# A change to a kernel

A Trainium2 kernel in raw Bass. Each change is traced through the code before it is run; then its result is given, and at the end why.

## The inputs

The reference program's inputs, by name, type and shape:

~~~text
x: float32 [8, 512, 512]
ctx_1024: float32 [8, 512, 512]
mask_BxSxS2_fk0: float32 [8, 512, 512]
L0_xattn_weights: float32 [512, 512]
L0_xattn_bias: float32 [512]
L0_ffn_weight_q: int8 [512, 512]
L0_ffn_weight_scale: float32 [512]
L0_ffn_bias: float32 [512]
~~~

## The kernel

This version passes the check below. Parts that the changes do not touch are left out, as marked.

~~~python
from contextlib import ExitStack
import concourse.bass as bass
from concourse import mybir
F32 = mybir.dt.float32
F32R = mybir.dt.float32r
BF16 = mybir.dt.bfloat16
I8 = mybir.dt.int8
I32 = mybir.dt.int32
ALU = mybir.AluOpType
ACT = mybir.ActivationFunctionType
AX_X = mybir.AxisListType.X
P = 128
D = 512
NT = D // P
BLOCK = 32
QUADS = P // BLOCK
BATCHES = 8
ROWS = 512
TILES = BATCHES * ROWS // P
PER_BATCH = ROWS // P
SCORE_DIV = 0.72
LN_EPS = 1e-5
QUANT_EPS = 1e-6
QMAX = 127.0
ROUND_MAGIC = 1.5 * 2.0 ** 23
BODY = 2 * PER_BATCH
PHASE = PER_BATCH
HEAD = -PER_BATCH
LOOP_FIRST = PER_BATCH
LOOPS = (TILES - 2 * PER_BATCH) // BODY
TAIL = LOOP_FIRST + LOOPS * BODY
TAIL_STEPS = PER_BATCH + 2
FILLS = 9
WARM_UPS = 7
BETWEEN = 3
LAST_WARM_UPS = 8
BY_PE_ROWS = 2
SUMS_FROM = PER_BATCH + 1
START_GAP = 96
BY_PE = TAIL - 2
LAST = TILES - 1
HALF = D // 2
def exists(base, n):
    return not isinstance(base, int) or 0 <= base + n < TILES
def last_batch(base):
    return isinstance(base, int) and base == TAIL
def in_loop(base):
    return not isinstance(base, int)
def steady(base, d):
    return not isinstance(base, int) or 0 < base + d < TAIL
def slot(n, ring):
    return (PHASE + n) % ring
def wait_count(eng, sem, base, n):
    if isinstance(base, int):
        if base + n > 0:
            eng.wait_ge(sem, base + n)
    else:
        assert LOOP_FIRST + n > 0
        eng.wait_ge(sem, base + n)
def wait_dma(eng, sems, base, n):
    ring = len(sems)
    uses = (PHASE + n) // ring + 1
    eng.wait_ge(sems[slot(n, ring)], base * (16 // ring) + (16 * uses - PHASE * (16 // ring)))
def wait_pair(eng, sems, base, n):
    uses = (PHASE + n) // 4
    eng.wait_ge(sems[slot(n, 4) // 2], base * (4 * QUADS) + (16 * uses - 4 * PHASE) * QUADS)
def wait_blocks(eng, sems, base, n):
    eng.wait_ge(sems[slot(n, 2)], base * (8 * QUADS) + 8 * QUADS * (n - n % 2))
def wait_rows(eng, sem, base, n):
    stored = n + 1 - BY_PE_ROWS
    if isinstance(base, int):
        if base + stored > 0:
            eng.wait_ge(sem, 16 * (base + stored))
    else:
        assert LOOP_FIRST + stored > 0
        eng.wait_ge(sem, base * 16 + 16 * stored)
def run_steps(eng, step, tail_steps=TAIL_STEPS):
    for d in range(PER_BATCH, BODY):
        step(HEAD, d)
    with eng.Fori(0, LOOPS) as pair:
        base = eng.snap(pair * BODY + LOOP_FIRST)
        for d in range(BODY):
            step(base, d)
    for d in range(tail_steps):
        step(TAIL, d)
def xattn_ffn_kernel(nc, x, ctx_rows, mask, weights, attn_bias, weight_q, weight_scale, ffn_bias, out):
    x_rows = x.rearrange("b s d -> (b s) d")
    ctx_flat = ctx_rows.rearrange("b s d -> (b s) d")
    mask_rows = mask.rearrange("b q k -> (b q) k")
    out_rows = out.rearrange("b s d -> (b s) d")
    norm_rows = nc.dram_tensor("norm_rows", [TILES * P, D], F32, kind="Internal").ap()
    with ExitStack() as stack:
        def sb(name, shape, dt=F32):
            return stack.enter_context(nc.sbuf_tensor(name, shape, dt))
        def bank(name):
            return stack.enter_context(nc.psum_tensor(name, [P, D], F32))
        def sem(name):
            return stack.enter_context(nc.semaphore(name))
        def sems(name, n):
            return [sem(f"{name}{i}") for i in range(n)]
        start_gap = sb("start_gap", [P, START_GAP])
        w_hi = sb("w_hi", [P, NT, D], F32R)
        w_lo = sb("w_lo", [P, NT, D], F32R)
        ct_hi = sb("ct_hi", [P, 2, NT, ROWS], F32R)
        ct_lo = sb("ct_lo", [P, 2, NT, ROWS], F32R)
        vw_hi = sb("vw_hi", [P, 2, PER_BATCH, D], F32R)
        vw_lo = sb("vw_lo", [P, 2, PER_BATCH, D], F32R)
# ... lines 108 to 136 left out
        mask_in = sb("mask_in", [P, 4, D])
        x_norm = sb("x_norm", [P, 2, D])
        probs = sb("probs", [P, 2, D])
        x1 = sb("x1", [P, 2, D])
# ... lines 141 to 145 left out
        ffn_out = sb("ffn_out", [P, 2, D])
        out_tile = sb("out_tile", [P, 2, D])
        stats1 = sb("stats1", [P, 4, 6])
        meanvar1 = sb("meanvar1", [P, 4, 2])
# ... lines 150 to 182 left out
        last_ffn_banks = [ps_attn, ps_xt]
        x_loaded = sems("x_loaded", 8)
        x_blocks_loaded = sems("x_blocks_loaded", 2)
        ctx_loaded = sems("ctx_loaded", 2)
        mask_loaded = sems("mask_loaded", 4)
        out_stored = sems("out_stored", 2)
        last_stored = sem("last_stored")
        first_ctx_loaded = sems("first_ctx_loaded", PER_BATCH)
        w_loaded = sems("w_loaded", NT)
        attn_bias_loaded = sem("attn_bias_loaded")
        wq_loaded = sem("wq_loaded")
# ... lines 194 to 197 left out
        identity_ready = sem("identity_ready")
        identity16_ready = sem("identity16_ready")
        w_hi_ready = sem("w_hi_ready")
        w_lo_ready = sem("w_lo_ready")
        ones_r_ready = sem("ones_r_ready")
        bias_terms_ready = sem("bias_terms_ready")
        bias_hi_ready = sem("bias_hi_ready")
        bias_lo_ready = sem("bias_lo_ready")
        bias_w_done = sem("bias_w_done")
        bias_w_ready = sem("bias_w_ready")
        wq_rows_ready = sem("wq_rows_ready")
        wq_turned = sem("wq_turned")
        scores_done = sem("scores_done")
        first_xt_done = sem("first_xt_done")
        first_ct_done = sem("first_ct_done")
        ct_raw_ready = sem("ct_raw_ready")
        vw_done = sem("vw_done")
        pt_done = sem("pt_done")
        attn_done = sem("attn_done")
        ut_done = sem("ut_done")
        ffn_done = sem("ffn_done")
        stats1_ready = sem("stats1_ready")
        meanvar1_ready = sem("meanvar1_ready")
        scaled1_ready = sem("scaled1_ready")
        x_sum_ready = sem("x_sum_ready")
        neg_mean_ready = sem("neg_mean_ready")
        x_squares_ready = sem("x_squares_ready")
        var_eps1_ready = sem("var_eps1_ready")
        rstd1_ready = sem("rstd1_ready")
        norm1_ready = sem("norm1_ready")
        x_norm_ready = sem("x_norm_ready")
        norm_rows_stored = sem("norm_rows_stored")
        xt_raw_ready = sem("xt_raw_ready")
        xt_hi_ready = sem("xt_hi_ready")
        xt_lo_ready = sem("xt_lo_ready")
        ct_hi_ready = sem("ct_hi_ready")
        ct_lo_ready = sem("ct_lo_ready")
        vw_hi_ready = sem("vw_hi_ready")
        vw_lo_ready = sem("vw_lo_ready")
        pt_hi_ready = sem("pt_hi_ready")
        pt_lo_ready = sem("pt_lo_ready")
        neg_max_ready = sem("neg_max_ready")
        exp_ready = sem("exp_ready")
        inv_sum_ready = sem("inv_sum_ready")
        probs_ready = sem("probs_ready")
        x_plus_ready = sem("x_plus_ready")
        x1_ready = sem("x1_ready")
        x1_plus_ready = sem("x1_plus_ready")
        stats2_ready = sem("stats2_ready")
        meanvar2_ready = sem("meanvar2_ready")
        var_eps2_ready = sem("var_eps2_ready")
        rstd2_ready = sem("rstd2_ready")
        x1_neg_ready = sem("x1_neg_ready")
        abs_max_ready = sem("abs_max_ready")
        q_range_ready = sem("q_range_ready")
        inv_range_ready = sem("inv_range_ready")
        x_scale_ready = sem("x_scale_ready")
        neg_gain_ready = sem("neg_gain_ready")
        x1_round_ready = sem("x1_round_ready")
        x1_int_ready = sem("x1_int_ready")
        xq_t_ready = sem("xq_t_ready")
        xq_t_turned = sems("xq_t_turned", 2)
        ffn_out_ready = sem("ffn_out_ready")
        out_ready = sem("out_ready")
        last_attn_done = sem("last_attn_done")
        last_ffn_done = sem("last_ffn_done")
        last_x1_ready = sem("last_x1_ready")
        last_x1_round_ready = sem("last_x1_round_ready")
        last_x1_int_ready = sem("last_x1_int_ready")
        last_stats2_ready = sem("last_stats2_ready")
        last_ffn_out_ready = sem("last_ffn_out_ready")
        last_out_ready = sem("last_out_ready")
        def col(tile, n):
            k = slot(n, 4)
            return tile[:, k:k + 1]
        def summed(base, n):
            return exists(base, n) and (not isinstance(base, int) or base + n >= SUMS_FROM)
        def batch_of(n):
            return slot(n, BODY) // PER_BATCH
        def is_tile(base, n, tile):
            return isinstance(base, int) and base + n == tile
        def ffn_bank(base, n):
            return ps_scores if is_tile(base, n, LAST - 1) else ps_ffn
        def half_of(h):
            return slice(h * HALF, (h + 1) * HALF)
        def flat(ap):
            return ap.rearrange("p t d -> p (t d)")
        block = stack.enter_context(nc.Block())
        @block.sync
        def _(sp):
            def load_x(tile, k):
                sp.dma_start(x_in[:, k, :], x_rows[bass.ds(tile, P), :]).then_inc(x_loaded[k], 16)
            def load_blocks(into, src, row, n, tiles, loaded):
                k = slot(n, 4)
                rows = src[bass.ds(row, tiles * P), :].rearrange("(a i) d -> i a d", i=BLOCK)
                for b in range(QUADS):
                    blocks = into[b * BLOCK:(b + 1) * BLOCK, k:k + tiles, :]
                    sp.dma_start(blocks.rearrange("i t (a c) -> i (t a) c", a=QUADS),
                                 rows[:, :, b * P:(b + 1) * P]).then_inc(loaded[k // 2], 16)
            def store_rows(base, n, row):
                wait_count(sp, x_norm_ready, base, n + 1)
                sp.dma_start(norm_rows[bass.ds(row, P), :], x_norm[:, slot(n, 2), :]).then_inc(norm_rows_stored, 16)
            def load_rows(base, n, row):
                quads = norm_rows[bass.ds(row, P), :].rearrange("(a i) d -> i a d", i=BLOCK)
                wait_rows(sp, norm_rows_stored, base, n)
                for b in range(QUADS):
                    blocks = x_blocks[b * BLOCK:(b + 1) * BLOCK, slot(n, 4), :]
                    sp.dma_start(blocks.rearrange("i (a c) -> i a c", a=QUADS),
                                 quads[:, :, b * P:(b + 1) * P]).then_inc(x_blocks_loaded[slot(n, 2)], 16)
            def load_mask(tile, k):
                sp.dma_start(mask_in[:, k, :], mask_rows[bass.ds(tile, P), :]).then_inc(mask_loaded[k], 16)
            load_x(0, 0)
            for t in range(PER_BATCH):
                sp.dma_start(ctx_in[:, t, :], ctx_flat[t * P:(t + 1) * P, :]).then_inc(first_ctx_loaded[t], 16)
            for t in range(NT):
                sp.dma_start(w_raw[:, t, :], weights.rearrange("(p t) e -> p t e", t=NT)[:, t, :]) \
                    .then_inc(w_loaded[t], 16)
            with nc.allow_non_contiguous_dma(reason="512 bias values, one per partition and chunk"):
                sp.dma_start(attn_bias_col[:, :], attn_bias.rearrange("(p t) -> p t", t=NT)) \
                    .then_inc(attn_bias_loaded, 16)
            load_x(1 * P, 1)
            sp.wait_ge(first_ct_done, 2)
            load_blocks(ctx_in, ctx_flat, PER_BATCH * P, PER_BATCH, 2, ctx_loaded)
            load_mask(0, 0)
            load_x(2 * P, 2)
            sp.dma_start(wq_words[:, :, :], weight_q.rearrange("(t p) i -> p t i", p=P)).then_inc(wq_loaded, 16)
            load_x(3 * P, 3)
            load_mask(1 * P, 1)
            sp.wait_ge(first_ct_done, PER_BATCH)
            load_blocks(ctx_in, ctx_flat, (PER_BATCH + 2) * P, PER_BATCH + 2, 2, ctx_loaded)
            def load_ffn_constants():
                sp.dma_start(ffn_bias_wide[:, :], ffn_bias.rearrange("(a d) -> a d", a=1).to_broadcast([P, D])) \
                    .then_inc(ffn_bias_loaded, 16)
                sp.dma_start(wscale_wide[:, :], weight_scale.rearrange("(a d) -> a d", a=1).to_broadcast([P, D])) \
                    .then_inc(wscale_loaded, 16)
            def step(base, d, row):
                n = d + 4
                if n % 2 == 0 and exists(base, n) and not is_tile(base, n, PER_BATCH) \
                        and not is_tile(base, n, PER_BATCH + 2):
                    wait_count(sp, ct_raw_ready, base, n - 4 + 2 - PER_BATCH)
                    load_blocks(ctx_in, ctx_flat, row + n * P, n, 2, ctx_loaded)
                n = d + 1
                if is_tile(base, n, BY_PE_ROWS):
                    sp.wait_ge(w_lo_ready, NT)
                    sp.wait_ge(bias_terms_ready, NT)
                if exists(base, n) and not is_tile(base, n, 1):
                    load_rows(base, n, row + n * P)
                n = d + 4
                if exists(base, n):
                    wait_count(sp, x1_ready, base, n - 8 + 1)
                    load_x(row + n * P, slot(n, 8))
                n = d + 2
                if exists(base, n):
                    wait_count(sp, probs_ready, base, n - 4 + 1)
                    load_mask(row + n * P, slot(n, 4))
                if is_tile(base, d, 1):
                    load_ffn_constants()
                if is_tile(base, d, 1):
                    sp.wait_ge(wq_rows_ready, 1)
                    for o in range(NT):
                        sp.dma_start_transpose(wq_t[:, :, o * P:(o + 1) * P], wq_rows[:, o, :]) \
                            .then_inc(wq_turned, 16)
                n = d + 2
                if exists(base, n):
                    store_rows(base, n, row + n * P)
                if exists(base, d - 2) and not last_batch(base):
                    wait_count(sp, x1_int_ready, base, d - 2 + 1)
                    wait_count(sp, ffn_done, base, d - 2 - 1)
                    sp.nop(nofuse=True)
                    k = slot(d, 2)
                    sp.dma_start_transpose(xq_t[:, k, :, :], x1_int[:, k, :]).then_inc(xq_t_turned[k], 16)
                n = d - 4
                if is_tile(base, n, LAST):
                    for h in range(2):
                        sp.wait_ge(last_out_ready, h + 1)
                        sp.dma_start(out_rows[LAST * P:TILES * P, half_of(h)], last_out[:, half_of(h)]) \
                            .then_inc(last_stored, 16)
                elif exists(base, n):
                    wait_count(sp, out_ready, base, n + 1)
                    k = slot(n, 2)
                    sp.dma_start(out_rows[bass.ds(row + n * P, P), :], out_tile[:, k, :]) \
                        .then_inc(out_stored[k], 16)
            for d in range(PER_BATCH, BODY):
                step(HEAD, d, HEAD * P)
            with sp.Fori(0, LOOPS) as pair:
                base = sp.snap(pair * BODY + LOOP_FIRST)
                row = sp.snap(pair * (BODY * P) + LOOP_FIRST * P)
                for d in range(BODY):
                    step(base, d, row)
            for d in range(TAIL_STEPS + 2):
                step(TAIL, d, TAIL * P)
            sp.wait_ge(out_stored[0], 16 * (TILES // 2))
            sp.wait_ge(out_stored[1], 16 * (TILES // 2 - 1))
            sp.wait_ge(last_stored, 2 * 16)
        @block.tensor
        def _(pe):
            def warm_up(bank_, products):
                for _ in range(products):
                    nc.tensor.matmul(bank_[:, 0:P], ones[:, :], ones[:, :], start=True, stop=True)
            def transpose4(bank_, src, done, eye=identity):
                for t in range(NT):
                    last = nc.tensor.transpose(bank_[:, t * P:(t + 1) * P], src[:, t * P:(t + 1) * P], eye[:, :])
                last.then_inc(done, 1)
            def product3(bank_, lhs_hi, lhs_lo, rhs_hi, rhs_lo, done, before=None):
                for t in range(NT):
                    if before:
                        before(t)
                    nc.tensor.matmul(bank_, lhs_hi(t), rhs_hi(t), start=(t == 0), stop=False)
                    nc.tensor.matmul(bank_, lhs_hi(t), rhs_lo(t), start=False, stop=False)
                    last = nc.tensor.matmul(bank_, lhs_lo(t), rhs_hi(t), start=False, stop=(t == NT - 1))
                last.then_inc(done, 1)
            def first_scores():
                for h in range(2):
                    def pass_(lhs, rhs, first=False, last=False):
                        for t in range(NT):
                            product = nc.tensor.matmul(ps_scores[:, half_of(h)], lhs[:, 0, t, :],
                                                       rhs[:, 0, t, half_of(h)], start=(first and t == 0),
                                                       stop=(last and t == NT - 1))
                        return product
                    pe.wait_ge(xt_hi_ready, 1)
# ... lines 418 to 424 left out
            def ctx_times_w(base, n, bank_):
                j = slot(n, PER_BATCH)
                half = batch_of(n)
                product3(bank_[:, :], lambda t: ct_hi[:, half, t, j * P:(j + 1) * P],
                         lambda t: ct_lo[:, half, t, j * P:(j + 1) * P],
                         lambda t: w_hi[:, t, :], lambda t: w_lo[:, t, :], vw_done,
                         before=(lambda t: pe.wait_ge(w_lo_ready, t + 1)) if is_tile(base, n, 0) else None)
            def add_bias_terms():
                pe.wait_ge(ones_r_ready, 1)
                pe.wait_ge(bias_lo_ready, 1)
                pe.wait_ge(vw_lo_ready, 2)
                nc.tensor.matmul(ps_attn[:, :], ones_r[:, :], bias_terms_hi[:, :], start=True, stop=False)
                nc.tensor.matmul(ps_attn[:, :], ones_r[:, :], bias_terms_lo[:, :], start=False,
                                 stop=True).then_inc(bias_w_done, 1)
            def turn_row_tile(n, done):
                pe.wait_ge(x_norm_ready, n + 1)
                for i in range(NT):
                    last = nc.tensor.transpose(ps_xt[:, i * P:(i + 1) * P],
                                               x_norm[:, slot(n, 2), :].rearrange("p (c t) -> p t c", t=NT)[:, i, :],
                                               identity[:, :])
                last.then_inc(done, 1)
# ... lines 446 to 459 left out
            def step(base, d):
                if is_tile(base, d, 0):
                    first_scores()
                    for t in range(2):
                        ctx_times_w(base, d + t, first_vw_banks[t])
                elif exists(base, d):
                    k = slot(d, 2)
                    half = batch_of(d)
# ... lines 468 to 473 left out
                def turn_integers(n):
                    if is_tile(base, n, LAST):
                        pe.wait_ge(last_x1_int_ready, 1)
                    else:
                        wait_count(pe, x1_int_ready, base, n + 1)
                    if not is_tile(base, n, BY_PE):
                        pe.wait_ge(xq_t_ready, base + n - BY_PE)
                    transpose4(ps_ut[:, :].bitcast(BF16), x1_int[:, slot(n, 2), :], ut_done, identity16)
                def turn_probs(n):
                    wait_count(pe, probs_ready, base, n + 1)
                    wait_count(pe, pt_lo_ready, base, n)
                    transpose4(ps_pt, probs[:, slot(n, 2), :], pt_done)
                def turn_last_probs(t):
                    if t == NT // 2:
                        turn_probs(LAST - TAIL)
                def attend_last(k1, half1):
                    pe.wait_ge(pt_hi_ready, TILES)
# ... lines 491 to 517 left out
                def feed_forward(n):
                    if last_batch(base):
                        pe.wait_ge(xq_t_ready, base + n + 1 - BY_PE)
                    else:
# ... lines 522 to 524 left out
                    if is_tile(base, n, LAST):
# ... lines 526 to 530 left out
                        return
                    if not is_tile(base, n, LAST - 1):
                        wait_count(pe, ffn_out_ready, base, n)
                    for t in range(NT):
                        last = nc.tensor.matmul(ffn_bank(base, n)[:, :], xq_t[:, slot(n, 2), t, :], wq_t[:, t, :],
                                                start=(t == 0), stop=(t == NT - 1))
                    last.then_inc(ffn_done, 1)
                if last_batch(base):
                    if d > 0 and exists(base, d):
                        feed_forward(d - 3)
                    if exists(base, d - 1):
# ... lines 542 to 554 left out
                else:
                    if exists(base, d - 1):
                        attend(d - 1)
                    if not is_tile(base, d, 0):
                        turn_probs(d)
                    if exists(base, d - 2) and not is_tile(base, d - 2, 0):
                        feed_forward(d - 2)
                if is_tile(base, d, 0):
# ... lines 563 to 567 left out
                if exists(base, d + 4):
                    n = d + 4
                    wait_count(pe, ct_lo_ready, base, n + 1)
                    wait_count(pe, vw_lo_ready, base, n if not is_tile(base, n, PER_BATCH) else d + 1)
                    ctx_times_w(base, n, ps_vw)
                if is_tile(base, d - 2, 0):
                    feed_forward(d - 2)
            run_steps(pe, step)
        @block.scalar
        def _(act):
            def split_ctx(n, whole):
                j = slot(n, PER_BATCH)
                nc.scalar.activation(ct_hi[:, batch_of(n), :, j * P:(j + 1) * P], whole,
                                     ACT.Copy).then_inc(ct_hi_ready, 1)
            def normalise(base, n):
                k = slot(n, 4)
                wait_count(act, norm1_ready, base, n + 1)
                if exists(base, n - 2) and not is_tile(base, n - 2, 0) and not is_tile(base, n - 2, 1):
                    wait_rows(act, norm_rows_stored, base, n - 2)
                nc.scalar.activation(x_norm[:, slot(n, 2), :], x_in[:, slot(n, 8), :], ACT.Identity,
                                     bias=norm1[:, k, 1:2], scale=norm1[:, k, 0:1]).then_inc(x_norm_ready, 1)
            def add_up_x(base, n):
                wait_dma(act, x_loaded, base, n)
                if is_tile(base, n, SUMS_FROM):
                    act.wait_ge(xt_lo_ready, BY_PE_ROWS)
                nc.scalar.activation(ps_xt[:, :], x_in[:, slot(n, 8), :], ACT.Identity,
                                     accum_out=col(x_sum, n)).then_inc(x_sum_ready, 1)
            def add_up_squares(base, n):
                wait_count(act, neg_mean_ready, base, n + 1 - SUMS_FROM)
                nc.scalar.activation(ps_xt[:, :], x_in[:, slot(n, 8), :], ACT.Square,
                                     bias=scaled1[:, slot(n, 4), 0:1], scale=1.0,
                                     accum_out=col(x_squares, n)).then_inc(x_squares_ready, 1)
            def split_x(n, whole):
                nc.scalar.activation(flat(xt_hi[:, slot(n, 2), :, :]), whole, ACT.Copy).then_inc(xt_hi_ready, 1)
            def split_vw(base, n, bank_):
                wait_count(act, vw_done, base, n + 1)
                nc.scalar.activation(vw_hi[:, batch_of(n), slot(n, PER_BATCH), :], bank_[:, :],
                                     ACT.Copy).then_inc(vw_hi_ready, 1)
            act.wait_ge(ones_ready, 1)
            nc.scalar.activation(ones_r[:, :], ones[:, :], ACT.Copy).then_inc(ones_r_ready, 1)
            for t in range(PER_BATCH):
                if t == 1:
                    normalise(HEAD, PER_BATCH)
                if t == PER_BATCH // 2:
                    act.wait_ge(first_xt_done, 1)
                    split_x(PER_BATCH, ps_xt[:, :])
                act.wait_ge(first_ct_done, t + 1)
                split_ctx(PER_BATCH + t, first_ct_banks[t][:, :].rearrange("p (t k) -> p t k", t=NT))
            for t in range(NT):
                act.wait_ge(w_loaded[t], 16)
                nc.scalar.activation(w_hi[:, t, :], w_raw[:, t, :], ACT.Copy).then_inc(w_hi_ready, 1)
            normalise(HEAD, PER_BATCH + 1)
            def step(base, d):
                def clear_integers(n):
                    act.wait_ge(ut_done, base + n + 1 - BY_PE)
                    wait_count(act, ffn_done, base, n - 1)
                    nc.scalar.activation(flat(xq_t[:, slot(n, 2), :, :]), ps_ut[:, :].bitcast(BF16)[:, 0:D],
                                         ACT.Copy).then_inc(xq_t_ready, 1)
                def round_integers(n):
                    wait_count(act, neg_gain_ready, base, n + 1)
                    nc.scalar.activation(x1_round[:, slot(n, 2), :], x1_neg[:, slot(n, 2), :], ACT.Identity,
                                         bias=round_magic[:, 0:1], scale=col(neg_gain, n)).then_inc(x1_round_ready, 1)
                def store_integers(n):
                    wait_count(act, x1_round_ready, base, n + 1)
                    if not isinstance(base, int) or base + n - 2 < BY_PE:
                        if exists(base, n - 2):
                            wait_dma(act, xq_t_turned, base, n - 2)
                    else:
                        act.wait_ge(ut_done, base + n - 1 - BY_PE)
                    nc.scalar.activation(x1_int[:, slot(n, 2), :], x1_round[:, slot(n, 2), :], ACT.Copy,
                                         bias=-ROUND_MAGIC).then_inc(x1_int_ready, 1)
                def split_next_ctx(n):
                    wait_count(act, ct_raw_ready, base, n + 1 - PER_BATCH)
                    split_ctx(n, ct_raw[:, slot(n, 2), :, :])
                if is_tile(base, d, 1):
                    split_next_ctx(d + 5)
                elif exists(base, d + 4) and not is_tile(base, d, 2):
                    split_next_ctx(d + 4)
                if exists(base, d):
                    wait_count(act, neg_max_ready, base, d + 1)
                    nc.scalar.activation(ps_scores[:, :], ps_scores[:, :], ACT.Exp, bias=col(neg_max, d),
                                         scale=1.0, accum_out=col(prob_sum, d)).then_inc(exp_ready, 1)
                if is_tile(base, d, 0):
                    normalise(base, d + 2)
                    for t in range(2):
                        split_vw(base, d + t, first_vw_banks[t])
                    act.wait_ge(bias_terms_ready, NT)
                    nc.scalar.activation(bias_terms_hi[:, :], bias_terms[:, :], ACT.Copy).then_inc(bias_hi_ready, 1)
                    act.wait_ge(first_xt_done, 2)
                    split_x(d + 1, ps_xt[:, :])
                    split_next_ctx(d + 5)
                elif exists(base, d + 1):
                    wait_count(act, xt_raw_ready, base, d + 2 - BY_PE_ROWS)
                    split_x(d + 1, flat(xt_raw[:, slot(d + 1, 2), :, :]))
                if summed(base, d + 4):
                    add_up_x(base, d + 4)
                def centre(n):
                    wait_count(act, meanvar2_ready, base, n + 1)
                    nc.scalar.activation(x1_neg[:, slot(n, 2), :], x1[:, slot(n, 2), :], ACT.Identity,
                                         bias=meanvar2[:, slot(n, 4), 0:1], scale=-1.0).then_inc(x1_neg_ready, 1)
                if is_tile(base, d - 1, LAST):
                    clear_integers(d - 3)
                    centre(d - 1)
                if last_batch(base) and d > 0 and not is_tile(base, d - 2, LAST):
                    round_integers(d - 2)
                    if not is_tile(base, d, LAST):
                        store_integers(d - 2)
                late = last_batch(base) and exists(base, d + 1)
                if last_batch(base) and not exists(base, d):
                    clear_integers(d - 2)
                if exists(base, d):
                    wait_count(act, pt_done, base, d + 1)
                    nc.scalar.activation(flat(pt_hi[:, slot(d, 2), :, :]), ps_pt[:, :],
                                         ACT.Copy).then_inc(pt_hi_ready, 1)
                if is_tile(base, d, LAST):
                    store_integers(d - 2)
                if late:
                    clear_integers(d - 2)
                if is_tile(base, d, 0):
                    for t in range(2, PER_BATCH):
                        split_vw(base, d + t, first_vw_banks[t])
                    act.wait_ge(bias_w_done, 1)
                    nc.scalar.activation(bias_w[:, :], ps_attn[:, :], ACT.Copy).then_inc(bias_w_ready, 1)
                if summed(base, d + 4):
                    add_up_squares(base, d + 4)
                if exists(base, d - 1) and not is_tile(base, d - 1, LAST):
                    centre(d - 1)
                if exists(base, d + 3):
                    normalise(base, d + 3)
                if exists(base, d + 4):
                    split_vw(base, d + 4, ps_vw)
                if exists(base, d - 1) and not last_batch(base):
                    round_integers(d - 1)
                    store_integers(d - 1)
            run_steps(act, step)
        @block.vector
        def _(dve):
            def lo_part(lo, whole, hi, ready):
                nc.vector.tensor_tensor(lo, whole, hi.bitcast(F32), ALU.subtract).then_inc(ready, 1)
            def split_x(base, n, whole):
                wait_count(dve, xt_hi_ready, base, n + 1)
                lo_part(flat(xt_lo[:, slot(n, 2), :, :]), whole, flat(xt_hi[:, slot(n, 2), :, :]), xt_lo_ready)
            def turn_x(base, n):
                wait_blocks(dve, x_blocks_loaded, base, n)
                wait_count(dve, xt_lo_ready, base, n - 1)
                turn_blocks(xt_raw[:, slot(n, 2), :, :], x_blocks[:, slot(n, 4), :], xt_raw_ready)
            def turn_blocks(into, blocks, ready):
                nc.vector.transpose(into.rearrange("p t (a i) -> p t a i", a=QUADS),
                                    blocks.rearrange("p (a j t) -> p t a j", a=QUADS, t=NT)).then_inc(ready, 1)
            def split_first_ctx(t):
                dve.wait_ge(ct_hi_ready, t + 1)
                lo_part(ct_lo[:, batch_of(PER_BATCH + t), :, t * P:(t + 1) * P],
                        first_ct_banks[t][:, :].rearrange("p (t k) -> p t k", t=NT),
                        ct_hi[:, batch_of(PER_BATCH + t), :, t * P:(t + 1) * P], ct_lo_ready)
            def turn_ctx(base, n):
                wait_pair(dve, ctx_loaded, base, n)
                wait_count(dve, ct_lo_ready, base, n - 1)
                turn_blocks(ct_raw[:, slot(n, 2), :, :], ctx_in[:, slot(n, 4), :], ct_raw_ready)
            def split_vw(base, n, bank_):
                j = slot(n, PER_BATCH)
                wait_count(dve, vw_hi_ready, base, n + 1)
                lo_part(vw_lo[:, batch_of(n), j, :], bank_[:, :], vw_hi[:, batch_of(n), j, :], vw_lo_ready)
            def x_statistics(base, n):
                wait_dma(dve, x_loaded, base, n)
                nc.vector.bn_stats(stats1[:, slot(n, 4), :], x_in[:, slot(n, 8), :]).then_inc(stats1_ready, 1)
                wait_count(dve, stats1_ready, base, n + 1)
            def x_mean_var(n):
                nc.vector.bn_aggr(meanvar1[:, slot(n, 4), :], stats1[:, slot(n, 4), :]).then_inc(meanvar1_ready, 1)
# ... lines 736 to 756 left out
            def step(base, d):
                def scale_ffn(n):
                    wait_count(dve, ffn_done, base, n + 1)
                    wait_count(dve, x_scale_ready, base, n + 1)
                    if is_tile(base, n, 0):
                        dve.wait_ge(wscale_loaded, 16)
                    wait_count(dve, out_ready, base, n - 1)
                    nc.vector.scalar_tensor_tensor(out=ffn_out[:, slot(n, 2), :], in0=ffn_bank(base, n)[:, :],
                                                   scalar=col(x_scale, n), in1=wscale_wide[:, :], op0=ALU.mult,
                                                   op1=ALU.mult).then_inc(ffn_out_ready, 1)
                def split_probs(n):
                    wait_count(dve, pt_hi_ready, base, n + 1)
                    lo_part(flat(pt_lo[:, slot(n, 2), :, :]), ps_pt[:, :], flat(pt_hi[:, slot(n, 2), :, :]),
                            pt_lo_ready)
                def largest(n):
                    wait_count(dve, x1_neg_ready, base, n + 1)
                    nc.vector.tensor_reduce(col(abs_max, n), x1_neg[:, slot(n, 2), :], AX_X, ALU.max,
                                            apply_absolute_value=True).then_inc(abs_max_ready, 1)
                def gains(n):
                    wait_count(dve, abs_max_ready, base, n + 1)
                    wait_count(dve, rstd2_ready, base, n + 1)
                    nc.vector.tensor_scalar(col(q_range, n), col(abs_max, n), col(rstd2, n), QUANT_EPS,
                                            ALU.mult, ALU.max).then_inc(q_range_ready, 1)
                    wait_count(dve, q_range_ready, base, n + 1)
                    nc.vector.reciprocal(col(inv_range, n), col(q_range, n)).then_inc(inv_range_ready, 1)
                    nc.vector.tensor_scalar(col(x_scale, n), col(q_range, n), 1.0 / QMAX, None,
                                            ALU.mult).then_inc(x_scale_ready, 1)
                    wait_count(dve, inv_range_ready, base, n + 1)
                    nc.vector.tensor_scalar(col(neg_gain, n), col(inv_range, n), col(rstd2, n), -QMAX,
                                            ALU.mult, ALU.mult).then_inc(neg_gain_ready, 1)
                def quantisation(n):
                    largest(n)
                    gains(n)
                def residual_last(h):
                    n = LAST - TAIL
                    if h == 0:
                        dve.wait_ge(x_plus_ready, TILES)
# ... lines 794 to 803 left out
                def aggregate_last():
                    n = LAST - TAIL
                    dve.wait_ge(last_stats2_ready, 2)
                    nc.vector.bn_aggr(meanvar2[:, slot(n, 4), :],
                                      last_stats2.rearrange("p h s -> p (h s)")).then_inc(meanvar2_ready, 1)
                def round_last():
                    n = LAST - TAIL
                    dve.wait_ge(neg_gain_ready, TILES)
                    nc.vector.tensor_scalar(x1_round[:, slot(n, 2), :], x1_neg[:, slot(n, 2), :], col(neg_gain, n),
                                            ROUND_MAGIC, ALU.mult, ALU.add).then_inc(last_x1_round_ready, 1)
                    dve.wait_ge(last_x1_round_ready, 1)
                    dve.wait_ge(ut_done, TILES - 2 - BY_PE)
                    nc.vector.tensor_scalar(x1_int[:, slot(n, 2), :], x1_round[:, slot(n, 2), :], ROUND_MAGIC, None,
                                            ALU.subtract).then_inc(last_x1_int_ready, 1)
                def finish_last():
                    n = LAST - TAIL
                    dve.wait_ge(x1_plus_ready, TILES)
                    for h in range(2):
                        dve.wait_ge(last_ffn_done, h + 1)
                        nc.vector.scalar_tensor_tensor(out=last_out[:, half_of(h)], in0=last_ffn_banks[h][:, 0:HALF],
                                                       scalar=col(x_scale, n), in1=wscale_wide[:, half_of(h)],
                                                       op0=ALU.mult, op1=ALU.mult).then_inc(last_ffn_out_ready, 1)
                        dve.wait_ge(last_ffn_out_ready, h + 1)
                        nc.vector.tensor_tensor(last_out[:, half_of(h)], last_out[:, half_of(h)],
                                                last_x1_plus[:, half_of(h)], ALU.add).then_inc(last_out_ready, 1)
                def turn_tiles():
                    if exists(base, d + 4) and not is_tile(base, d, 1) and not is_tile(base, d, 2):
                        turn_ctx(base, d + 4)
                    if exists(base, d + 1) and last_batch(base):
                        turn_x(base, d + 1)
                turn_tiles()
# ... lines 835 to 844 left out
                if is_tile(base, d, LAST):
                    gains(d - 2)
                elif is_tile(base, d - 1, LAST):
                    largest(d - 2)
                elif last_batch(base) and d > 0:
                    quantisation(d - 2)
                if is_tile(base, d - 2, LAST):
# ... lines 852 to 863 left out
                if is_tile(base, d, 0):
                    x_mean_var(d + 3)
                if exists(base, d) and not steady(base, d):
                    nc.vector.reciprocal(col(inv_sum, d), col(prob_sum, d)).then_inc(inv_sum_ready, 1)
                if is_tile(base, d, 0):
# ... lines 869 to 873 left out
                    split_x(base, d + 1, ps_xt[:, :])
                elif exists(base, d + 1):
                    split_x(base, d + 1, flat(xt_raw[:, slot(d + 1, 2), :, :]))
                if is_tile(base, d, 1):
                    x_mean_var(d + 3)
                if last_batch(base) and d > 0 and exists(base, d):
                    scale_ffn(d - 3)
                if is_tile(base, d - 1, LAST):
                    residual_last(1)
                    aggregate_last()
                    gains(d - 2)
                elif exists(base, d - 1):
                    n = d - 1
                    if is_tile(base, d, LAST):
# ... lines 888 to 898 left out
                    if steady(base, d):
                        nc.vector.reciprocal(col(inv_sum, d), col(prob_sum, d)).then_inc(inv_sum_ready, 1)
                        nc.vector.bn_aggr(meanvar2[:, slot(n, 4), :],
                                          stats2[:, slot(n, 4), :]).then_inc(meanvar2_ready, 1)
                if exists(base, d - 2) and not last_batch(base) and not is_tile(base, d - 2, 0):
                    scale_ffn(d - 2)
                if exists(base, d - 1) and not is_tile(base, d - 1, LAST) and not steady(base, d):
                    n = d - 1
                    nc.vector.bn_aggr(meanvar2[:, slot(n, 4), :], stats2[:, slot(n, 4), :]).then_inc(meanvar2_ready, 1)
                if exists(base, d) and not is_tile(base, d, LAST):
                    split_probs(d)
                if is_tile(base, d, 0):
                    for t in range(2, PER_BATCH):
                        split_vw(base, d + t, first_vw_banks[t])
                if exists(base, d - 1) and not last_batch(base):
                    quantisation(d - 1)
                if is_tile(base, d, 0):
# ... lines 916 to 924 left out
        def _(pool):
# ... lines 926 to 940 left out
            def norm_factors(base, n):
# ... lines 942 to 953 left out
                wait_count(pool, var_eps1_ready, base, n + 1)
                wait_count(pool, x_norm_ready, base, n - 4 + 1)
                nc.gpsimd.tensor_tensor(norm1[:, k, 0:1], col(var_eps1, n), minus_half[:, :],
                                        ALU.pow).then_inc(rstd1_ready, 1)
# ... lines 958 to 966 left out
            def step(base, d):
                def add_up(n):
                    wait_count(pool, ffn_out_ready, base, n + 1)
                    wait_count(pool, x1_plus_ready, base, n + 1)
                    if not isinstance(base, int) or base + n >= 2:
                        wait_dma(pool, out_stored, base, n - 2)
                    nc.gpsimd.tensor_tensor(out_tile[:, slot(n, 2), :], ffn_out[:, slot(n, 2), :],
                                            x1_plus[:, slot(n, 2), :], ALU.add).then_inc(out_ready, 1)
                def split_next_ctx(n):
                    j = slot(n, PER_BATCH)
                    wait_count(pool, ct_hi_ready, base, n + 1)
                    nc.gpsimd.tensor_tensor(ct_lo[:, batch_of(n), :, j * P:(j + 1) * P], ct_raw[:, slot(n, 2), :, :],
                                            ct_hi[:, batch_of(n), :, j * P:(j + 1) * P].bitcast(F32),
                                            ALU.subtract).then_inc(ct_lo_ready, 1)
                if is_tile(base, d, 1):
                    split_next_ctx(d + 5)
                elif exists(base, d + 4) and not is_tile(base, d, 2):
                    split_next_ctx(d + 4)
                if summed(base, d + 4):
# ... lines 986 to 994 left out
                if exists(base, d):
                    wait_dma(pool, x_loaded, base, d)
                    if is_tile(base, d, 0):
                        pool.wait_ge(bias_w_ready, 1)
                    wait_count(pool, x_norm_ready, base, d + 1)
                    nc.gpsimd.tensor_tensor(x_in[:, slot(d, 8), :], x_in[:, slot(d, 8), :], bias_w[:, :],
                                            ALU.add).then_inc(x_plus_ready, 1)
                if last_batch(base) and d > 0 and exists(base, d):
                    add_up(d - 3)
                if exists(base, d - 1):
# ... lines 1005 to 1019 left out
                    nc.gpsimd.tensor_tensor(into, x1[:, slot(n, 2), :], ffn_bias_wide[:, :],
                                            ALU.add).then_inc(x1_plus_ready, 1)
                if last_batch(base):
                    if is_tile(base, d - 2, LAST):
                        add_up(d - 4)
                        add_up(d - 3)
                elif exists(base, d - 2):
                    add_up(d - 2)
            run_steps(pool, step)
_INS = ['x', 'ctx_1024', 'mask_BxSxS2_fk0', 'L0_xattn_weights', 'L0_xattn_bias', 'L0_ffn_weight_q',
        'L0_ffn_weight_scale', 'L0_ffn_bias']
def kernel(**inputs):
# ... lines 1032 to 1037 left out
    for name in _INS:
# ... lines 1039 to 1042 left out
        args.append(nc.dram_tensor(f"in_{name}_dram", a.shape, _mybir.dt.from_np(a.dtype), kind="ExternalInput").ap())
    shape = arrays["in_x_dram"].shape
    args.append(nc.dram_tensor("out_0_dram", shape, _mybir.dt.from_np(_np.dtype("float32")),
# ... lines 1046 to 1050 left out
~~~

## The check

Each version is built for the chip and then run in the instruction-level simulator with its race detector on. The run must end, and the outputs must be finite and agree with the reference within bounds. A version can fail by a data race, a semaphore race, a deadlock, NaN or inf, wrong values, a read of memory that it has not written, or a refusal by the build. The simulator fills memory that was never written with NaN and refuses most reads of bytes that still belong to an earlier tile.

## Change 1, to the kernel above

~~~diff
--- before.py
+++ after.py
@@ -66,14 +66,13 @@
     eng.wait_ge(sems[slot(n, 4) // 2], base * (4 * QUADS) + (16 * uses - 4 * PHASE) * QUADS)
 def wait_blocks(eng, sems, base, n):
     eng.wait_ge(sems[slot(n, 2)], base * (8 * QUADS) + 8 * QUADS * (n - n % 2))
-def wait_rows(eng, sem, base, n):
-    stored = n + 1 - BY_PE_ROWS
+def wait_rows(eng, sems, base, n):
     if isinstance(base, int):
-        if base + stored > 0:
-            eng.wait_ge(sem, 16 * (base + stored))
+        if base + n >= BY_PE_ROWS:
+            eng.wait_ge(sems[slot(n, 2)], 16 * ((base + n) // 2))
     else:
-        assert LOOP_FIRST + stored > 0
-        eng.wait_ge(sem, base * 16 + 16 * stored)
+        assert LOOP_FIRST + n >= BY_PE_ROWS
+        eng.wait_ge(sems[slot(n, 2)], base * 8 + 16 * (n // 2))
 def run_steps(eng, step, tail_steps=TAIL_STEPS):
     for d in range(PER_BATCH, BODY):
         step(HEAD, d)
@@ -226,7 +225,7 @@
         rstd1_ready = sem("rstd1_ready")
         norm1_ready = sem("norm1_ready")
         x_norm_ready = sem("x_norm_ready")
-        norm_rows_stored = sem("norm_rows_stored")
+        norm_rows_stored = sems("norm_rows_stored", 2)
         xt_raw_ready = sem("xt_raw_ready")
         xt_hi_ready = sem("xt_hi_ready")
         xt_lo_ready = sem("xt_lo_ready")
@@ -294,9 +293,6 @@
                     blocks = into[b * BLOCK:(b + 1) * BLOCK, k:k + tiles, :]
                     sp.dma_start(blocks.rearrange("i t (a c) -> i (t a) c", a=QUADS),
                                  rows[:, :, b * P:(b + 1) * P]).then_inc(loaded[k // 2], 16)
-            def store_rows(base, n, row):
-                wait_count(sp, x_norm_ready, base, n + 1)
-                sp.dma_start(norm_rows[bass.ds(row, P), :], x_norm[:, slot(n, 2), :]).then_inc(norm_rows_stored, 16)
             def load_rows(base, n, row):
                 quads = norm_rows[bass.ds(row, P), :].rearrange("(a i) d -> i a d", i=BLOCK)
                 wait_rows(sp, norm_rows_stored, base, n)
@@ -357,9 +353,6 @@
                     for o in range(NT):
                         sp.dma_start_transpose(wq_t[:, :, o * P:(o + 1) * P], wq_rows[:, o, :]) \
                             .then_inc(wq_turned, 16)
-                n = d + 2
-                if exists(base, n):
-                    store_rows(base, n, row + n * P)
                 if exists(base, d - 2) and not last_batch(base):
                     wait_count(sp, x1_int_ready, base, d - 2 + 1)
                     wait_count(sp, ffn_done, base, d - 2 - 1)
@@ -372,7 +365,7 @@
                         sp.wait_ge(last_out_ready, h + 1)
                         sp.dma_start(out_rows[LAST * P:TILES * P, half_of(h)], last_out[:, half_of(h)]) \
                             .then_inc(last_stored, 16)
-                elif exists(base, n):
+                elif last_batch(base) and not is_tile(base, n, TAIL - PER_BATCH):
                     wait_count(sp, out_ready, base, n + 1)
                     k = slot(n, 2)
                     sp.dma_start(out_rows[bass.ds(row + n * P, P), :], out_tile[:, k, :]) \
@@ -597,6 +590,9 @@
                 nc.scalar.activation(ps_xt[:, :], x_in[:, slot(n, 8), :], ACT.Square,
                                      bias=scaled1[:, slot(n, 4), 0:1], scale=1.0,
                                      accum_out=col(x_squares, n)).then_inc(x_squares_ready, 1)
+            def store_rows(base, n, row):
+                wait_count(act, x_norm_ready, base, n + 1)
+                act.dma_start(norm_rows[bass.ds(row, P), :], x_norm[:, slot(n, 2), :]).then_inc(norm_rows_stored[slot(n, 2)], 16)
             def split_x(n, whole):
                 nc.scalar.activation(flat(xt_hi[:, slot(n, 2), :, :]), whole, ACT.Copy).then_inc(xt_hi_ready, 1)
             def split_vw(base, n, bank_):
@@ -647,8 +643,14 @@
                     wait_count(act, neg_max_ready, base, d + 1)
                     nc.scalar.activation(ps_scores[:, :], ps_scores[:, :], ACT.Exp, bias=col(neg_max, d),
                                          scale=1.0, accum_out=col(prob_sum, d)).then_inc(exp_ready, 1)
+                n = d - 3
+                if exists(base, n) and not last_batch(base):
+                    wait_count(act, out_ready, base, n + 1)
+                    act.dma_start(out_rows[bass.ds((base + n) * P, P), :], out_tile[:, slot(n, 2), :]) \
+                        .then_inc(out_stored[slot(n, 2)], 16)
                 if is_tile(base, d, 0):
                     normalise(base, d + 2)
+                    store_rows(base, d + 2, (base + d + 2) * P)
                     for t in range(2):
                         split_vw(base, d + t, first_vw_banks[t])
                     act.wait_ge(bias_terms_ready, NT)
@@ -696,6 +698,8 @@
                     normalise(base, d + 3)
                 if exists(base, d + 4):
                     split_vw(base, d + 4, ps_vw)
+                if exists(base, d + 3):
+                    store_rows(base, d + 3, (base + d + 3) * P)
                 if exists(base, d - 1) and not last_batch(base):
                     round_integers(d - 1)
                     store_integers(d - 1)
~~~

### Trace

1. The diff, hunk by hunk.
- `wait_rows`: takes a list of two semaphores, picks `slot(n, 2)`, new target.
- `norm_rows_stored`: one semaphore becomes two.
- SP `store_rows` definition removed.
- SP step: the call for tile d+2 removed.
- SP output store: condition becomes `last_batch(base) and not is_tile(base, n, TAIL - PER_BATCH)`.
- ACT: new `store_rows`, a DMA from `x_norm` to `norm_rows`.
- ACT step: after the Exp, a store of `out_tile` for n = d-3 outside the last batch; at tile 0, `store_rows` of tile 2.
- ACT step: after `split_vw`, `store_rows` of d+3.

2. Constants. TILES = 32, BODY = 8, HEAD = -4, LOOPS = 3, TAIL = 28. The loop bases are 4, 12 and 20. Every base is 4 mod 8, so `slot(n, 2)` is the parity of tile T = base+n.

3. Are all rows stored once? ACT at tile 0 stores tile 2 and then tile 3 (d+3). Tile 1 stores 4, tile 27 stores 30, tile 28 stores 31, and tile 29 fails `exists`. That gives 2..31, once each. Tiles 0 and 1 are turned by PE and `load_rows` skips them: in HEAD the first d+1 is tile 1, excluded.

4. Do the counts match? Even tiles 2, 4, 6 give semaphore 0 the values 16, 32, 48; the target is 16*(T//2), so 16, 32, 48. Odd tiles 3, 5 give 16 and 32; 3//2 = 1 and 5//2 = 2. In the loop, base 4 and n = 1 (tile 5): 32 + 0 = 32. Base 12, n = 4 (tile 16): 96 + 32 = 128 = 16*8. Last, TAIL with n = 3: 16*15 = 240, and odd tiles 3..31 number 15. The assertion needs n >= -2; SP passes d+1 and ACT passes d+1, both at least 1.

5. Can two row stores in flight share one semaphore? The Trainium skill's DMA page warns that such increments mix. The store of T+2 waits `x_norm_ready` for T+2, and `normalise(T+2)` first runs `wait_rows(act, ..., n - 2)`, which is full completion of T. For tile 4 this is semaphore 0 at 16. So same-parity stores are serial, and neighbours use different semaphores. The same wait protects `x_norm` from being overwritten under the DMA.

6. Does the DMA on ACT read finished data? ACT program order would not be enough, but `wait_count(act, x_norm_ready, base, n + 1)` stands in front of `act.dma_start`. For tile 2 it waits for 3, for tile 3 for 4. The producer is `normalise` just before, so the wait is always satisfiable.

7. Did SP's old `x_norm_ready` wait protect something else? `load_rows(T)` overwrites `x_blocks` slot T%4, last read by `turn_x(T-4)`. The store of T is issued in ACT step T-3, after `split_x(T-2)` waited `xt_raw_ready` to T-3, which counts tiles 2..T-2. So the reader of T-4 is finished, and so is the load of T-2 on the same `x_blocks_loaded` semaphore. SP then waits for store T. The chain stands. `load_x` depends on `x1_ready`; `x_plus` behind it waits `x_norm_ready`, ordering ACT's read of `x_in`.

8. Are all outputs stored once? ACT in HEAD at d = 7: n = 4, tile 0. Loop steps 4..27 store 1..24. In TAIL, SP sees n = d-4 for d = 0..7, tiles 24..31: 24 is excluded, 25..30 go out through the `elif`, 31 takes the halves. Even tiles 0..30 give 16*16 and odd 1..29 give 16*15, as the final waits ask. The targets agree.

9. Ordering on `out_stored` over two queues. `add_up(T)` waits `out_stored` for T-2 before it writes `out_tile`, and the store of T waits `out_ready` T+1. So store 26 on SP cannot be issued before store 24 on ACT has landed; likewise 25 after 23. No increments mix, and the slot is not overwritten early.

10. SP also lost its `out_ready` wait in the loop. Which SP write leaned on it? `load_mask` waits `probs_ready`, `load_blocks` waits `ct_raw_ready`, `load_x` waits `x1_ready`. The transpose into `xq_t` waits `ffn_done` for tile T-4 at step T, the previous user of that slot. Each has its own guard. ACT's stores are plain copies; the transposes all remain on SP, so no second transpose stream appears.

11. Can ACT's new wait deadlock? In ACT step T it needs `add_up(T-3)`, issued at the end of Pool step T-1. That needs `scale_ffn(T-3)` (DVE step T-1), `feed_forward(T-3)` (PE step T-1) and the transpose of T-3 (SP step T-1), fed by `store_integers(T-3)` in ACT step T-2. Pool step T-1 also needs `ct_hi` of T+3 and, by the summing position, values from ACT step T-1. SP step T-1 first needs rows of T, stored in ACT step T-3. DVE step T-1 needs `xt_hi` of T, from ACT step T-1. Nothing printed reaches into ACT step T after the Exp.

12. First trip: ACT tile 3 waits for `out_ready` 1. `feed_forward(0)` ends PE step 2, after `ctx_times_w(6)`, which needs `ct_lo` 7 and `vw_lo` 6, from ACT step 1 work. The place of DVE's `scale_ffn(0)` is in left-out lines. Pool's `add_up(0)` closes Pool step 2, so only a late placement in DVE step 3 could matter; nothing printed shows one.

13. Tail: `add_up(26)` in Pool step 29 waits for store 24, issued in ACT step 27 after Pool step 26. `add_up(27)` waits for store 25, issued by SP at d = 1 on `out_ready` 26 from Pool step 27. No cycle.

14. Startup: SP tile 1 blocks in `load_rows(2)` until ACT step 0 stores tile 2, right after Exp 0. Its inputs (mask 0, x loads) are issued in SP's prologue. `load_ffn_constants` follows in SP step 1, and ACT step 0 does not need it.

15. Legality. ACT is an HWDGE issuer by the skill; both transfers are fp32 copies between SBUF and DRAM. `(base + n) * P` equals SP's `row + n * P`, for example (4-3)*128 = 128; `base` is snapped in ACT's `run_steps`, and products of it are already used in waits.

16. Weighing: no printed line gives a fault. The riskiest new access is the ACT output store, closed by `wait_count(act, out_ready, base, n + 1)` and Pool's `wait_dma(pool, out_stored, base, n - 2)`. What remains is the unseen place of `scale_ffn(0)`. The forecast is a pass.

Verdict before the run: it passes the check (chance of passing: 85 in 100).

### Result

The version passed the check. It also gave the right result on a Trainium2 chip.

## Why change 1 passed

A near version failed with a semaphore race:

~~~text
SemaphoreRace: Activation (I-1596) increments semaphore 164:norm_rows_stored from 16 to 32 and is not ordered after SP (I-83)'s wait for it >= 16, which can be met by Activation (I-1572) (incremented it to 16) and also by this update: on hardware the wait may pass after either.
~~~

From that version to this one:

~~~diff
--- before.py
+++ after.py
@@ -67,12 +67,11 @@
 def wait_blocks(eng, sems, base, n):
     eng.wait_ge(sems[slot(n, 2)], base * (8 * QUADS) + 8 * QUADS * (n - n % 2))
-def wait_rows(eng, sem, base, n):
-    stored = n + 1 - BY_PE_ROWS
+def wait_rows(eng, sems, base, n):
     if isinstance(base, int):
-        if base + stored > 0:
-            eng.wait_ge(sem, 16 * (base + stored))
+        if base + n >= BY_PE_ROWS:
+            eng.wait_ge(sems[slot(n, 2)], 16 * ((base + n) // 2))
     else:
-        assert LOOP_FIRST + stored > 0
-        eng.wait_ge(sem, base * 16 + 16 * stored)
+        assert LOOP_FIRST + n >= BY_PE_ROWS
+        eng.wait_ge(sems[slot(n, 2)], base * 8 + 16 * (n // 2))
 def run_steps(eng, step, tail_steps=TAIL_STEPS):
     for d in range(PER_BATCH, BODY):
@@ -227,5 +226,5 @@
         norm1_ready = sem("norm1_ready")
         x_norm_ready = sem("x_norm_ready")
-        norm_rows_stored = sem("norm_rows_stored")
+        norm_rows_stored = sems("norm_rows_stored", 2)
         xt_raw_ready = sem("xt_raw_ready")
         xt_hi_ready = sem("xt_hi_ready")
@@ -594,5 +593,5 @@
             def store_rows(base, n, row):
                 wait_count(act, x_norm_ready, base, n + 1)
-                act.dma_start(norm_rows[bass.ds(row, P), :], x_norm[:, slot(n, 2), :]).then_inc(norm_rows_stored, 16)
+                act.dma_start(norm_rows[bass.ds(row, P), :], x_norm[:, slot(n, 2), :]).then_inc(norm_rows_stored[slot(n, 2)], 16)
             def split_x(n, whole):
                 nc.scalar.activation(flat(xt_hi[:, slot(n, 2), :, :]), whole, ACT.Copy).then_inc(xt_hi_ready, 1)
~~~

The weak place is the handoff of `norm_rows` from ACT to SP. `load_rows` for tile T waits on the semaphore, and a later store's increment must be ordered after that wait or after the increments that the wait counts.

In the near version ACT increments one `norm_rows_stored`. Step 0 stores tiles 2 and 3, and store 3 follows neither SP's step 1 wait for tile 2 nor the increment of store 2. The message shows this: the wait for 16 can also be met by the update from 16 to 32. It names `Activation (I-1572)`, `Activation (I-1596)` and `SP (I-83)`, likely store 2, store 3 and `load_rows` of tile 2. The missing order after the wait is the message's. The Trainium skill's DMA page adds that increments of two DMAs in flight can mix on one semaphore.

`norm_rows_stored[slot(n, 2)]` moves the next increment of a semaphore to store T+2, in ACT step T-1. There `wait_count(act, xt_raw_ready, base, d + 2 - BY_PE_ROWS)` waits for T-1 turns, tiles 2 to T. `turn_x` of T needs the blocks that SP loads after its wait, so the wait precedes the increment. `normalise` of T+2 also waits for store T to land.

The original kernel was safe with one semaphore because SP waited in `load_rows` before issuing the next `store_rows` in the same step.

The trace in hindsight. The forecast was right. Step 5 decided it: same-parity stores are serial and neighbours use different semaphores. It treats mixed DMA increments, and the serial stores already put each next increment after those that SP's wait counts, though it does not ask whether SP's wait precedes that increment. Step 7 supplies that second order through `xt_raw_ready`, though for the reuse of `x_blocks`, so the rule is met both ways without being stated.



Step 12 rested on left-out lines for the place of `scale_ffn(0)`, and step 11 partly on unprinted waits. The pass settles that no deadlock arises there in the simulator; the correct chip run shows the same for that run.

To carry over. When DMA stores move to another engine's queue while the consumer's wait stays behind, check that each semaphore's next increment is ordered after that wait or after the increments that it counts, since program order on the old queue may have supplied it.
